# A change to a kernel

A Trainium2 kernel in raw Bass. Each change is traced through the code before it is run; then its result is given, and at the end why.

## The inputs

From the reference program:

~~~python
kernel_name = 'mk_recurrent_d1_jaxref_r8_1856e0'
~~~

The reference program's inputs, by name, type and shape:

~~~text
L0_attn_x: float32 [2, 1024, 512]
L0_attn_w_qkv: float32 [1536, 512]
L0_attn_b_qkv: float32 [1536]
L0_attn_w_out: float32 [512, 512]
L0_attn_b_out: float32 [512]
L0_ffn_w_gate: float32 [8, 170, 64]
L0_ffn_w_up: float32 [8, 170, 64]
L0_ffn_w_down: float32 [8, 64, 170]
~~~

## The kernel

This version passes the check below. Parts that the changes do not touch are left out, as marked.

~~~python
import concourse.bass as bass
from concourse import mybir
from contextlib import ExitStack
B, S, D, H = 2, 1024, 512, 32
HD = D // H
T = B * S
P = 128
KT = D // P
CH = 512
NCH = T // CH
TT = CH // P
OC = 8
HO, DO = 1366 // OC, D // OC
HID = OC * HO
HT = -(-HID // P)
GRP = HO // 2
EPS = 1e-5
TRIPLES = [(1, 2, 3), (1, 4, 5), (1, 7, 6), (2, 4, 6), (2, 5, 7), (3, 4, 7), (3, 6, 5)]
QH = 4
# ... lines 20 to 35 stand in the diff
def octonion():
    by = [[None] * OC for _ in range(OC)]
    by[0][0] = (0, 1.0)
    for i in range(1, OC):
        by[i][i] = (0, 1.0)
        by[i][0] = (i, 1.0)
        by[0][i] = (i, -1.0)
# ... lines 43 to 48 left out
QK0, V0, GU0, DN0 = 0, 2 * KT, 2 * KT + TT, 2 * KT + TT + 2 * HT
TILES = DN0 + TT
LAST = NCH - 1
LN_AT = [1, 2, 3, 6, 7]
LN_STEPS = 4 + 4 + 1 + 4 + 4
# ... lines 54 to 80 left out
STEPS = steps()
NST = len(STEPS)
COLS = [sum(w for _, _, w in blocks) for _, blocks in STEPS]
# ... lines 84 to 90 stand in the diff
PSLOTS = 5
LATE = [t % SLOTS for t in (QUADS - 3, QUADS - 2)]
def position(u, i):
# ... lines 94 to 96 left out
    if isinstance(u, int) and u == QUADS:
        return QUADS * NITEM - 1, (QUADS * NITEM - 1) % MRING
    return u * NITEM - 1 + i, (i - 1) % MRING
# ... lines 100 to 110 stand in the diff
    whole, done, out, spent = sum(m[3] for m in main) * (1 if lead else LAST_PACE), 0, [], 0
    for m in main:
        out.append(m[:3])
        done += m[3]
        while items and (spent + cost[0] / 2) * whole <= done * (sum(cost) + spent):
            spent += cost.pop(0)
# ... lines 117 to 127 stand in the diff
    r_scr = nc.dram_tensor("r_scr", [B, 2, NQ, QH, CH], f32, kind="Internal").ap()
    xf = x.rearrange("b s d -> (b s) d")
    outf = out.rearrange("b s d -> (b s) d")
    top = ExitStack()
    with top:
        def alloc(stack, name, shape, dt):
            return stack.enter_context(nc.sbuf_tensor(name, shape, dt))
        def sem(name):
            return top.enter_context(nc.semaphore(name))
        psum = top.enter_context(nc.psum_tensor("psum", [P, 8, CH], f32))
# ... lines 138 to 145 stand in the diff
        OH = alloc(top, "OH", [P, KT, D], f32r)
        OL = alloc(top, "OL", [P, KT, D], f32r)
        X16 = alloc(top, "X16", [P, 2, KT, CH], f16)
# ... lines 149 to 153 left out
        MG = alloc(ffn, "MG", [P, KT, 2, HID], f16)
        MD = alloc(ffn, "MD", [P, HT, D], f16)
# ... lines 156 to 165 left out
        s_const = sem("s_const")
        x_loaded = sem("x_loaded")
        x_tile_loaded = [sem(f"x_tile_loaded{i}") for i in range(TT)]
        w0_loaded = [sem(f"w0_loaded{i}") for i in range(KT)]
        w_loaded = [sem(f"w_loaded{i}") for i in range(4)]
        ffn_loaded = sem("ffn_loaded")
        bias_loaded = sem("bias_loaded")
# ... lines 173 to 181 left out
        asum_done = sem("asum_done")
        mean_ready = sem("mean_ready")
# ... lines 184 to 190 left out
        md_done = sem("md_done")
# ... lines 192 to 198 stand in the diff
        qk_stored = [sem(f"qk_stored{i}") for i in range(2)]
        v_stored = [sem(f"v_stored{i}") for i in range(2)]
        g_stored = [sem(f"g_stored{i}") for i in range(2)]
        def evacuated(c, p):
            return c * TILES + TILES + p + 1
# ... lines 204 to 273 left out
        one = ExitStack()
        with one:
            WH = alloc(one, "WH", [P, KT, 3 * D], f32r)
            WL = alloc(one, "WL", [P, KT, 3 * D], f32r)
            XH = alloc(one, "XH", [P, KT, CH], f32r)
            XL = alloc(one, "XL", [P, KT, CH], f32r)
# ... lines 280 to 282 left out
            wslot = [wraw[i // 2][:, i % 2 * KT * D:(i % 2 + 1) * KT * D].rearrange("p (t d) -> p t d", t=KT) for i in range(4)]
            NMDN = OC // 2 * ND
            MDn = wnat[:, 0:NMDN // 2].bitcast(bf16).rearrange("p (k i d) -> p k i d", k=OC // 2, i=OC)
# ... lines 286 to 292 stand in the diff
            var_eps = alloc(one, "var_eps", [P, TT], f32)
            std = alloc(one, "std", [P, TT], f32)
            rstd0 = alloc(one, "rstd0", [P, TT], f32)
            rstd = alloc(one, "rstd", [P, TT], f32)
# ... lines 297 to 304 stand in the diff
            NWT = 4 * KT
# ... lines 306 to 308 left out
            RING = 6
            def bank_of(p):
                return banks[2 + p % RING]
# ... lines 312 to 375 left out
            def _(sp):
                def load_weight(og):
                    src = w_qkv[og * D:(og + 1) * D, :] if og < 3 else w_out
                    sp.dma_start(wslot[og], src.rearrange("(t p) d -> p t d", p=P)).then_inc(w_loaded[og], 16)
# ... lines 380 to 388 stand in the diff
                def chunk(c):
                    sp.wait_ge(xt_done, c * KT + KT)
                    sp.dma_start(xin[:], xf[bass.ds((c + 1) * CH, CH), :].rearrange("(t p) d -> p t d", p=P)).then_inc(x_loaded, 16)
# ... lines 392 to 395 left out
                for kt in range(KT):
                    sp.dma_start(wslot[0][:, :, kt * P:(kt + 1) * P], w_qkv[0:D, kt * P:(kt + 1) * P].rearrange("(t p) d -> p t d", p=P)
                                 ).then_inc(w0_loaded[kt], 16)
# ... lines 399 to 403 left out
                for r in range(2):
# ... lines 405 to 415 stand in the diff
            @block.gpsimd
# ... lines 417 to 461 stand in the diff
                    act.wait_ge(tt_done, n + 1)
                    src = banks[n % 2].bitcast(bf16)[:, 0:OC * (GRP + 1)].rearrange("p (j g o) -> p j g o", g=2, o=GRP + 1)
                    nc.scalar.activation(TTs[:, w, jq * (OC // 2):(jq + 1) * (OC // 2), :].rearrange("p j (g o) -> p j g o", g=2),
                                         src[:, :, :, 0:GRP], ACT.Identity).then_inc(tt_copied, 1)
                def place_down(i):
                    for k in range(OC):
                        j, sign = OCT[k][i]
                        rows = slice(DO * (k % 2), DO * (k % 2 + 1))
                        nc.scalar.mul(MDn[rows, k // 2, i, :], dtern[rows, j, :], sign).then_inc(mdn_done, 1)
# ... lines 471 to 495 left out
                act.wait_ge(asum_done, 1)
                for w in range(2):
                    nc.scalar.activation(gtern[:, w].rearrange("p g j d -> p (g j d)"), GN[:, w].rearrange("p g j d -> p (g j d)"), ACT.Abs,
# ... lines 499 to 507 stand in the diff
                later = beside_of(0)
# ... lines 509 to 526 left out
            def _(dve):
                chain = [0]
                def link(ins):
                    chain[0] += 1
                    ins.then_inc(dve_prep, 1)
                    dve.wait_ge(dve_prep, chain[0])
# ... lines 533 to 541 stand in the diff
                        dve.wait_ge(v_stored[t % 2], c * (TT // 2 * 16) + t // 2 * 16 + 16)
                        nc.vector.tensor_tensor(v_stage[t % 2][:].rearrange("p (q d h) -> p q h d", q=NQ, h=QH),
                                                bank_of(V0 + t).rearrange("p (q h d) -> p q h d", q=NQ, h=QH),
                                                bv_row[:].rearrange("p (q h d) -> p q h d", q=NQ, h=QH), ALU.add).then_inc(evac_done, 1)
# ... lines 546 to 562 left out
                def low_weight(n):
                    dve.wait_ge(wh_done, n + 1)
                    og, kt, hi, lo = weight(n)
                    nc.vector.tensor_tensor(lo, banks[2 + n % RING], hi.bitcast(f32), ALU.subtract).then_inc(wl_done, 1)
# ... lines 567 to 569 left out
                    dve_split(dve, 0, kt)
# ... lines 571 to 576 stand in the diff
                link(nc.vector.tensor_tensor(gu_scale[:], mean[:, 0:1], mean[:, 1:2], ALU.mult))
                link(nc.vector.tensor_scalar(ffn_scale[:], gu_scale[:], mean[:, 2:3], 1.0 / (X_SCALE * X_SCALE * H_SCALE), ALU.mult, ALU.mult))
                link(nc.vector.tensor_scalar(nhalf[:], mean[:], -0.5, None, ALU.mult))
# ... lines 580 to 618 left out
            def _(pe):
# ... lines 620 to 650 left out
                def transpose_weight(n):
# ... lines 652 to 658 left out
                    for t in range(TT):
                        last = nc.tensor.transpose(banks[2 + n % RING][:, t * P:(t + 1) * P], wslot[og][:, t, kt * P:(kt + 1) * P], identf[:])
                    last.then_inc(wt_done, 1)
# ... lines 662 to 665 left out
                    pe_transpose(pe, 0, kt)
# ... lines 667 to 675 stand in the diff
                        return
                    pe.wait_ge(tern_gu, 2)
                    for n in range(2 * TT_AT.index(m), 2 * TT_AT.index(m) + 2):
# ... lines 679 to 681 left out
                        dst = banks[n % 2].bitcast(bf16)
# ... lines 683 to 721 left out
        two = ExitStack()
        with two:
            ffn.close()
            AH = [alloc(two, f"AH{i}", [P, KT, CH], f32r) for i in range(2)]
            AL = [alloc(two, f"AL{i}", [P, KT, CH], f32r) for i in range(2)]
# ... lines 727 to 748 stand in the diff
            xres = [[x[t // 2][:, t % 2, :] for t in range(TT)] for x in xhalf]
            q_ones = sem("q_ones")
            v_ones = sem("v_ones")
            stacked = [sem(f"stacked{i}") for i in range(SLOTS)]
            max_filled = sem("max_filled")
# ... lines 754 to 760 stand in the diff
            o_copied = sem("o_copied")
# ... lines 762 to 766 left out
            num_loaded = [sem(f"num_loaded{i}") for i in range(NCH)]
            rec_loaded = [sem(f"rec_loaded{i}") for i in range(2)]
            tok_loaded = [sem(f"tok_loaded{i}") for i in range(NCH)]
# ... lines 770 to 774 left out
            gated_done = sem("gated_done")
# ... lines 776 to 782 stand in the diff
            pv_bank = banks[6]
            gated_banks = [banks[i] for i in (0, 1, 2, 3, 6)]
# ... lines 785 to 798 left out
            def _(sp):
                def load(t, s, free):
# ... lines 801 to 815 stand in the diff
                                 ).then_inc(stacked[s], 16)
# ... lines 817 to 823 stand in the diff
                                 ).then_inc(o_stored[c], 16)
                def step(t, s, ahead, lead):
# ... lines 826 to 829 left out
                    if ahead:
# ... lines 831 to 838 stand in the diff
                sp_gated(sp, LAST)
# ... lines 840 to 903 left out
                for c in range(NCH):
                    for t in range(TT):
                        if c < NCH - 1:
                            sp.wait_ge(fin_done, c * TT + t + 1)
                        else:
                            sp.wait_ge(last_done, t + 1)
                        sp.dma_start(outf[c * CH + t * P:c * CH + (t + 1) * P, :], xres[c][t]).then_inc(fin_stored, 16)
                sp.wait_ge(fin_stored, NCH * TT * 16)
            @block.gpsimd
            def _(pool):
# ... lines 914 to 927 stand in the diff
                    for n in range(NST):
                        for pair in range(2):
# ... lines 930 to 939 stand in the diff
                    act.wait_ge(pv_done, t * NST + n + 1 + PSLOTS)
                    act.wait_ge(o_stored[c], t * 16 + 16)
                    nc.scalar.activation(osum[c][:], pv_bank, ACT.Copy).then_inc(o_copied, 1)
                act_gated(act, LAST, gated_bank, lambda p: None)
                def high(c):
# ... lines 945 to 958 left out
            def _(dve):
                def read_max(t, i, s):
                    at, bank = position(t, i)
# ... lines 962 to 968 stand in the diff
                    if n == 1 and masked_tile(qb, k0, keys):
                        dve.wait_ge(s_const, CONSTS)
                        dve.wait_ge(max_read, at - 1 + MRING)
                        nc.vector.tensor_tensor_reduce(out=mshown[at % 2][:, 0:keys], in0=m_bank[bank][:, 0:keys], in1=ahead[:, CH - keys:], scale=1.0,
                                                       scalar=LOWEST, op0=ALU.add, op1=ALU.max, accum_out=dst.rearrange("p h q -> p (h q)")
                                                       ).then_inc(max_read, 1)
                        return
                    nc.vector.tensor_reduce(dst, m_bank[bank][:, 0:n * keys].rearrange("p (n k) -> p n k", n=n), AX.X, ALU.max
                                            ).then_inc(max_read, 1)
                def parts(t, s):
                    dve.wait_ge(max_read, position(t, NITEM - 1)[0] + 1 + MRING)
# ... lines 980 to 990 stand in the diff
                        read_max(t, i, t)
                        if (t, i) == (0, NITEM - 1):
                            parts(0, 0)
# ... lines 994 to 1010 left out
                def low(c):
# ... lines 1012 to 1017 left out
                def finish(c):
                    dve.wait_ge(tok_loaded[c], (1 + TT // 2) * 16)
# ... lines 1020 to 1035 stand in the diff
                normalise(0)
                low(0)
# ... lines 1038 to 1041 left out
                for c in range(2):
                    dve.wait_ge(o_stored[c], QUADS * 16 + 16)
# ... lines 1044 to 1049 left out
            def _(pe):
                def fill_max(t, i, s):
                    at, bank = position(t, i)
                    if i == 0:
                        if isinstance(t, int) and t == 0:
                            pe.wait_ge(q_ones, SLOTS * 2 * 16)
                        pe.wait_ge(stacked[s], stack_uses(t, s))
# ... lines 1057 to 1065 stand in the diff
                    masked = masked_tile(qb, k0, keys) and n > 1
                    rows, half = slice(u * HALF, u * HALF + ROWS_MAX), slice(u * HALF, (u + 1) * HALF)
                    tile = m_bank[bank][:, 0:n * keys].rearrange("p (n k) -> p n k", n=n)
                    for hh in range(n):
                        last = nc.tensor.matmul(tile[:, hh, :], Qs[s][rows, pair + hh, qb * P:(qb + 1) * P], Ks[s][rows, pair + hh, k0:k0 + keys],
                                                start=(hh == 0), stop=not masked and hh == n - 1)
                    if masked:
                        for r in range(2):
                            last = nc.tensor.matmul(tile[:, :, keys - P:], unit[half, r], causal[half, r].unsqueeze(1).to_broadcast([HALF, n, P]),
                                                    start=False, stop=(r == 1))
# ... lines 1076 to 1081 stand in the diff
                            rows = slice(u * HALF, u * HALF + ROWS_ALL)
                            last = nc.tensor.matmul(s_bank[pair][:, u, at:at + cols], Ks[s][rows, pair, kb * P:(kb + 1) * P],
                                                    Qs[s][rows, pair, (c + 1) * CH - cols:(c + 1) * CH], start=(at == 0), stop=n not in DIAG)
                    if n in DIAG:
                        apart = max(blocks[-1][1] // P, 1)
                        for r in range(2):
                            for u in range(2):
                                half = slice(u * HALF, (u + 1) * HALF)
                                squares = s_bank[pair][:, u, :].rearrange("p (a q) -> p a q", q=P)[:, 0:(len(blocks) - 1) * apart + 1:apart, r * HALF:(r + 1) * HALF]
                                last = nc.tensor.matmul(squares, causal[half, r], unit[half, 0, 0:HALF].unsqueeze(1).to_broadcast([HALF, len(blocks), HALF]),
                                                        start=False, stop=(r == 1))
                    last.then_inc(s_filled, 1)
                def products(t, n, s):
                    c, blocks = STEPS[n]
                    pe.wait_ge(exp_done, t * (2 * NST) + 2 * n + 2 + 2)
                    if blocks[0][0] == 0 and not (isinstance(t, int) and t == 0 and c == 0):
                        pe.wait_ge(o_copied, t * 2 + c)
                    for kb, at, cols in blocks:
                        for h in range(QH):
                            last = nc.tensor.matmul(pv_bank[32 * h:32 * h + 32, CH - cols:CH], Vs[s][:, kb, h::QH],
# ... lines 1102 to 1108 stand in the diff
                        elif kind == "products":
                            products(t + a, b, (s + a) % SLOTS)
                        else:
                            fill_max(t + a, b, (s + a) % SLOTS)
                def free(c, p):
                    if p - GU0 >= FRING:
                        pe.wait_ge(evac_done, evacuated(c, p - FRING))
# ... lines 1116 to 1130 left out
                for c in range(NCH):
# ... lines 1132 to 1136 left out
                    for t in range(TT):
# ... lines 1138 to 1140 left out
                        for kt in range(KT):
                            nc.tensor.matmul(bank, high[:, kt, tok], OH[:, kt, :], start=(kt == 0), stop=False)
                            nc.tensor.matmul(bank, high[:, kt, tok], OL[:, kt, :], start=False, stop=False)
                            last = nc.tensor.matmul(bank, low[:, kt, tok], OH[:, kt, :], start=False, stop=(kt == KT - 1))
                        last.then_inc(proj_done, 1)
def alibi_parts():
    import numpy as np
# ... lines 1148 to 1156 stand in the diff
    import concourse.bacc as bacc
    from concourse.bass_utils import run_bass_kernel_spmd
    nc = bacc.Bacc("TRN2", target_bir_lowering=False, num_devices=1)
# ... lines 1160 to 1166 stand in the diff
    return r.results[0]["out"]
~~~

## The check

Each version is built for the chip and then run in the instruction-level simulator with its race detector on. The run must end, and the outputs must be finite and agree with the reference within bounds. A version can fail by a data race, a semaphore race, a deadlock, NaN or inf, wrong values, a read of memory that it has not written, or a refusal by the build. The simulator fills memory that was never written with NaN and refuses most reads of bytes that still belong to an earlier tile.

## Change 1, to the kernel above

~~~diff
--- before.py
+++ after.py
@@ -20,16 +20,19 @@
 NQ = H // QH
 QUADS = B * NQ
 KB = S // P
-TERM_Q = [0, 0, 1]
-TERM_K = [0, 1, 0]
-ROWS_QK = HD * len(TERM_Q)
-ROWS_MAX = ROWS_QK + 2
+ROWS_QK = 3 * HD
+ROWS_MAX = ROWS_QK + 3
 ROWS_ALL = ROWS_MAX + 2
 HALF = P // 2
 PAIRS = QH // 2
+QK_BOUND = 2.0 ** 13
+QK_LARGEST = 2.0 ** 7
+M_SCALE = 2.0 ** 15
+EXPONENT = 0x7F800000
+HALF_BIAS = 127 << 22
 SLOTS = 3
 INV_SCALE = 4.0
-MASKED = -1.0e9 * INV_SCALE
+MASKED = -1.0e9 * INV_SCALE * QK_LARGEST * QK_LARGEST
 LOWEST = -3.0e38
 X_SCALE = 256.0
 H_SCALE = 2.0 ** -19
@@ -84,7 +87,7 @@
 DIAG = [n for n, (c, blocks) in enumerate(STEPS) if blocks[0][0] >= 4 * c]
 ENDS = [max(n for n, st in enumerate(STEPS) if st[0] == c) for c in range(S // CH)]
 LEAD = 11
-CONSTS = 13
+CONSTS = 15
 PARTS_COST = 900
 LAST_PACE = 0.7
 LAG = 3
@@ -100,11 +103,11 @@
 def interleave(first, ahead, lead):
     main = []
     for n in range(NST):
-        main += [("scores", 0, (n, pair), COLS[n] + P * len(STEPS[n][1]) * (n in DIAG)) for pair in range(2)]
         if n >= LAG:
             main.append(("products", 0, n - LAG, 4 * COLS[n - LAG]))
         elif not first:
             main.append(("products", -1, NST + n - LAG, 4 * COLS[NST + n - LAG]))
+        main += [("scores", 0, (n, pair), COLS[n] + P * len(STEPS[n][1]) * (n in DIAG)) for pair in range(2)]
     items = [(1, i) for i in range(LEAD, NITEM)] if ahead else []
     items += [(2, i) for i in (range(LEAD) if lead else [ROWS_AT])] if ahead else []
     cost = [PARTS_COST if i == ROWS_AT else MAXT[i - (i > ROWS_AT)][3] * MAXT[i - (i > ROWS_AT)][5] + 64 for _, i in items]
@@ -117,11 +120,11 @@
             out.append(("maximum", *items.pop(0)))
     return out + [("maximum", *x) for x in items]
 def program(nc, x, w_qkv, b_qkv, w_out, b_out, w_gate, w_up, w_down, alibi, out):
-    f32, f32r, bf16, f16 = mybir.dt.float32, mybir.dt.float32r, mybir.dt.bfloat16, mybir.dt.float16
+    f32, f32r, bf16, f16, i32 = mybir.dt.float32, mybir.dt.float32r, mybir.dt.bfloat16, mybir.dt.float16, mybir.dt.int32
     ALU, ACT, AX = mybir.AluOpType, mybir.ActivationFunctionType, mybir.AxisListType
-    q_scr = nc.dram_tensor("q_scr", [B, 2, D, S], f32, kind="Internal").ap()
-    k_scr = nc.dram_tensor("k_scr", [B, 2, D, S], f32, kind="Internal").ap()
-    a_scr = nc.dram_tensor("a_scr", [H, 4, S], f32, kind="Internal").ap()
+    q_scr = nc.dram_tensor("q_scr", [B, 2, D, S], f16, kind="Internal").ap()
+    k_scr = nc.dram_tensor("k_scr", [B, 2, D, S], f16, kind="Internal").ap()
+    c_scr = nc.dram_tensor("c_scr", [ROWS_MAX - ROWS_QK, PAIRS, S], f16, kind="Internal").ap()
     v_scr = nc.dram_tensor("v_scr", [T, D], f32, kind="Internal").ap()
     g_scr = nc.dram_tensor("g_scr", [T, D], f32, kind="Internal").ap()
     o_scr = nc.dram_tensor("o_scr", [B, 2, NQ, P, CH], f32, kind="Internal").ap()
@@ -138,8 +141,10 @@
         banks = [psum[:, i, :] for i in range(8)]
         identf = alloc(top, "identf", [P, P], f32)
         identb = alloc(top, "identb", [P, P], bf16)
+        ident16 = alloc(top, "ident16", [P, P], f16)
         causal = alloc(top, "causal", [P, 2, P], bf16)
         unit = alloc(top, "unit", [P, 2, P], bf16)
+        exp_scale = alloc(top, "exp_scale", [P, 1], f32)
         ahead = alloc(top, "ahead", [P, CH], bf16)
         ones = alloc(top, "ones", [P, P], f32)
         primer = alloc(top, "primer", [P, 16], f32)
@@ -192,7 +197,9 @@
         tile_done = sem("tile_done")
         evac_done = sem("evac_done")
         q1_done = sem("q1_done")
-        alibi_kept = sem("alibi_kept")
+        scale_ready = sem("scale_ready")
+        c_stored = sem("c_stored")
+        q3_done = sem("q3_done")
         sig_done = sem("sig_done")
         hh_done = sem("hh_done")
         hl_done = sem("hl_done")
@@ -286,7 +293,8 @@
             TTs = wnat[:, NMDN // 2:NMDN // 2 + ND].bitcast(bf16).rearrange("p (w j o) -> p w j o", w=2, j=OC)
             dneg = MDn[:, 0]
             gneg = TTs[0:GRP, 1].rearrange("p j o -> p (j o)")[:, 0:NG // 2]
-            qk_stage = [alloc(one, f"qk_stage{i}", [P, 2, CH], f32r) for i in range(2)]
+            qk_stage = [alloc(one, f"qk_stage{i}", [P, 2, CH], f16) for i in range(2)]
+            rest = [alloc(one, f"rest{i}", [P, CH], f32) for i in range(2)]
             v_stage = [alloc(one, f"v_stage{i}", [P, D], f32) for i in range(2)]
             stats = alloc(one, "stats", [P, TT, 6], f32)
             moments = alloc(one, "moments", [P, TT, 2], f32)
@@ -297,8 +305,17 @@
             newton = alloc(one, "newton", [P, 2, TT], f32)
             bq_col = alloc(one, "bq_col", [P, 2 * KT], f32)
             bv_row = alloc(one, "bv_row", [P, D], f32)
-            asum = alloc(one, "asum", [P, 3], f32)
+            asum = alloc(one, "asum", [P, 7], f32)
             mean = alloc(one, "mean", [P, 3], f32)
+            bound = alloc(one, "bound", [P, 2], f32)
+            root = alloc(one, "root", [P, 2], f32)
+            qk_scale = alloc(one, "qk_scale", [P, 2], f32)
+            both = alloc(one, "both", [P, 1], f32)
+            inverse = alloc(one, "inverse", [P, 1], f32)
+            bs_col = alloc(one, "bs_col", [P, 2 * KT], f32)
+            c_rows = alloc(one, "c_rows", [P, (ROWS_MAX - ROWS_QK) * PAIRS * S // P], f16)
+            squares = [MD[:, KT * i:KT * (i + 1), :].rearrange("p k d -> p (k d)").bitcast(bf16) for i in range(2)]
+            bsquares = MD[:, 2 * KT, 0:2 * KT].bitcast(bf16)
             half = alloc(one, "half", [P, 3], f32)
             nhalf = alloc(one, "nhalf", [P, 3], f32)
             gu_scale = alloc(one, "gu_scale", [P, 1], f32)
@@ -380,9 +397,9 @@
                 def store_qkv(c):
                     for m in range(2 * KT):
                         scr = q_scr if m < KT else k_scr
-                        sp.wait_ge(evac_done, evacuated(c, QK0 + m))
+                        sp.wait_ge(q3_done, c * 2 * KT + m + 1 + 2)
                         sp.dma_start(scr[bass.ds(c // 2, 1), :, (m % KT) * P:(m % KT + 1) * P, bass.ds(c % 2 * CH, CH)].rearrange("a r p t -> p (a r) t"),
-                                     qk_stage[m % 2][:].bitcast(f32)).then_inc(qk_stored[m % 2], 16)
+                                     qk_stage[m % 2][:]).then_inc(qk_stored[m % 2], 16)
                     for t in range(TT):
                         sp.wait_ge(evac_done, evacuated(c, V0 + t))
                         sp.dma_start(v_scr[bass.ds(c * CH + t * P, P), :], v_stage[t % 2][:]).then_inc(v_stored[t % 2], 16)
@@ -405,11 +422,12 @@
                     sp.dma_start(DN[DO * r:DO * (r + 1)], w_down.rearrange("j o d -> o j d")).then_inc(ffn_loaded, 16)
                 for og in range(2, 4):
                     load_weight(og)
-                sp.dma_start(a_scr, alibi).then_inc(alibi_kept, 16)
+                sp.wait_ge(scale_ready, 2)
+                sp.dma_start(c_scr.rearrange("r p t -> (r p t)").rearrange("(a t) -> a t", a=P), c_rows[:]).then_inc(c_stored, 16)
                 with sp.Fori(0, LAST) as c:
                     chunk(c)
                 store_qkv(LAST)
-                sp.wait_ge(alibi_kept, 16)
+                sp.wait_ge(c_stored, 16)
                 for i in range(2):
                     sp.wait_ge(qk_stored[i], NCH * KT * 16 + 16)
                     sp.wait_ge(v_stored[i], NCH * TT // 2 * 16 + 16)
@@ -417,45 +435,57 @@
             def _(pool):
                 nc.gpsimd.memset(identf[:], 0.0).then_inc(s_const, 1)
                 nc.gpsimd.memset(identb[:], 0.0).then_inc(s_const, 1)
+                nc.gpsimd.memset(ident16[:], 0.0).then_inc(s_const, 1)
                 nc.gpsimd.memset(causal[:], 0.0).then_inc(s_const, 1)
                 nc.gpsimd.memset(unit[:], 0.0).then_inc(s_const, 1)
                 nc.gpsimd.memset(ones[:], 1.0).then_inc(s_const, 1)
                 nc.gpsimd.memset(ahead[:], 0.0).then_inc(s_const, 1)
-                pool.wait_ge(s_const, 6)
+                pool.wait_ge(s_const, 7)
                 nc.gpsimd.affine_select(out=identf[:], in_=identf[:], compare_op=ALU.not_equal, fill=1.0, base=0,
                                         pattern=[[-1, P]], channel_multiplier=1).then_inc(s_const, 1)
                 nc.gpsimd.affine_select(out=identb[:], in_=identb[:], compare_op=ALU.not_equal, fill=1.0, base=0,
                                         pattern=[[-1, P]], channel_multiplier=1).then_inc(s_const, 1)
+                nc.gpsimd.affine_select(out=ident16[:], in_=ident16[:], compare_op=ALU.not_equal, fill=1.0, base=0,
+                                        pattern=[[-1, P]], channel_multiplier=1).then_inc(s_const, 1)
                 for u in range(2):
                     rows = slice(u * HALF, (u + 1) * HALF)
-                    pool.wait_ge(s_const, 8 + 2 * u)
+                    pool.wait_ge(s_const, 10 + 2 * u)
                     nc.gpsimd.affine_select(out=causal[rows], in_=causal[rows], compare_op=ALU.is_ge, fill=MASKED, base=0,
                                             pattern=[[HALF, 2], [-1, P]], channel_multiplier=1).then_inc(s_const, 1)
-                    pool.wait_ge(s_const, 9 + 2 * u)
+                    pool.wait_ge(s_const, 11 + 2 * u)
                     nc.gpsimd.affine_select(out=unit[rows], in_=unit[rows], compare_op=ALU.not_equal, fill=1.0, base=0,
                                             pattern=[[HALF, 2], [-1, P]], channel_multiplier=1).then_inc(s_const, 1)
-                pool.wait_ge(s_const, 12)
+                pool.wait_ge(s_const, 14)
                 nc.gpsimd.affine_select(out=ahead[:], in_=ahead[:], compare_op=ALU.is_ge, fill=MASKED, base=CH - P,
                                         pattern=[[-1, CH]], channel_multiplier=1).then_inc(s_const, 1)
                 pool.dma_start(bq_col[:], b_qkv[0:2 * D].rearrange("(t p) -> p t", p=P),
                                allow_slow_non_contiguous=True).then_inc(bias_loaded, 16)
                 pool.dma_start(bv_row[:], b_qkv[2 * D:3 * D].partition_broadcast(P)).then_inc(bias_loaded, 16)
                 nc.gpsimd.memset(primer[:, 0:1], 0.0).then_inc(evac_done, TILES)
+                nc.gpsimd.memset(primer[:, 15:16], 0.0).then_inc(q3_done, 2)
                 for i in range(2):
                     for n, ring in enumerate((qk_stored, v_stored, g_stored)):
                         nc.gpsimd.memset(primer[:, 1 + 3 * i + n:2 + 3 * i + n], 0.0).then_inc(ring[i], 16)
+                def third(c):
+                    for m in range(2 * KT):
+                        pool.wait_ge(evac_done, evacuated(c, QK0 + m))
+                        nc.gpsimd.tensor_tensor(qk_stage[m % 2][:, 1, :], rest[m % 2][:], qk_stage[m % 2][:, 0, :],
+                                                ALU.subtract).then_inc(q3_done, 1)
+                third(0)
                 pool.wait_ge(mdn_done, OC * OC)
                 pool_gated(pool, 0)
                 with pool.Fori(1, LAST) as c:
+                    third(c)
                     pool_gated(pool, c)
+                third(LAST)
             @block.scalar
             def _(act):
                 def first(c, behind=lambda m: None):
                     for m in range(2 * KT):
                         act.wait_ge(tile_done, c * TILES + QK0 + m + 1)
-                        act.wait_ge(qk_stored[m % 2], c * (KT * 16) + m // 2 * 16 + 16)
-                        nc.scalar.activation(qk_stage[m % 2][:, 0, :], bank_of(QK0 + m), ACT.Identity,
-                                             bias=bq_col[:, m:m + 1]).then_inc(q1_done, 1)
+                        act.wait_ge(q3_done, c * 2 * KT + m + 1)
+                        nc.scalar.activation(rest[m % 2][:], bank_of(QK0 + m), ACT.Identity, bias=bs_col[:, m:m + 1],
+                                             scale=qk_scale[:, m // KT:m // KT + 1]).then_inc(q1_done, 1)
                         behind(m)
                 def copy_ternary(n):
                     w, jq = divmod(n, 2)
@@ -499,9 +529,17 @@
                                          accum_out=asum[0:GRP, w:w + 1]).then_inc(asum_done, 1)
                 nc.scalar.activation(dtern[0:DO].rearrange("p j d -> p (j d)"), DN[0:DO].rearrange("p j d -> p (j d)"), ACT.Abs,
                                      accum_out=asum[0:DO, 2:3]).then_inc(asum_done, 1)
+                for kt in range(KT):
+                    act.wait_ge(w0_loaded[kt], 16)
+                act.wait_ge(w_loaded[1], 16)
+                act.wait_ge(bias_loaded, 32)
+                for i in range(2):
+                    nc.scalar.activation(squares[i], wslot[i].rearrange("p t d -> p (t d)"), ACT.Square, accum_out=asum[:, 3 + i:4 + i]).then_inc(asum_done, 1)
+                    nc.scalar.activation(bsquares[:, KT * i:KT * (i + 1)], bq_col[:, KT * i:KT * (i + 1)], ACT.Square,
+                                         accum_out=asum[:, 5 + i:6 + i]).then_inc(asum_done, 1)
                 for n in range(KT, NWT):
                     high_weight(n)
-                act.wait_ge(bias_loaded, 32)
+                act.wait_ge(scale_ready, 1)
                 first(0, behind_first)
                 for i in range(KT, ACT_DOWN):
                     place_down(i)
@@ -533,9 +571,8 @@
                 def qkv(c, behind=lambda m: None):
                     for m in range(2 * KT):
                         dve.wait_ge(q1_done, c * 2 * KT + m + 1)
-                        nc.vector.scalar_tensor_tensor(out=qk_stage[m % 2][:, 1, :], in0=bank_of(QK0 + m), scalar=bq_col[:, m:m + 1],
-                                                       in1=qk_stage[m % 2][:, 0, :].bitcast(f32), op0=ALU.add, op1=ALU.subtract
-                                                       ).then_inc(evac_done, 1)
+                        dve.wait_ge(qk_stored[m % 2], c * (KT * 16) + m // 2 * 16 + 16)
+                        nc.vector.tensor_copy(qk_stage[m % 2][:, 0, :], rest[m % 2][:]).then_inc(evac_done, 1)
                         behind(m)
                     for t in range(TT):
                         dve.wait_ge(tile_done, c * TILES + V0 + t + 1)
@@ -571,6 +608,18 @@
                 for n in range(KT, NWT):
                     low_weight(n)
                 dve.wait_ge(mean_ready, 1)
+                link(nc.vector.tensor_scalar(bound[:], banks[0][:, 3:5], (D + 1) / QK_BOUND ** 2, QK_LARGEST ** -2, ALU.mult, ALU.max))
+                link(nc.vector.reciprocal(root[:], bound[:]))
+                link(nc.vector.tensor_scalar(bound[:].bitcast(i32), root[:].bitcast(i32), 1, None, ALU.logical_shift_right))
+                link(nc.vector.tensor_scalar(root[:].bitcast(i32), bound[:].bitcast(i32), HALF_BIAS, None, ALU.add))
+                link(nc.vector.tensor_scalar(qk_scale[:].bitcast(i32), root[:].bitcast(i32), EXPONENT, None, ALU.bitwise_and))
+                for i in range(2):
+                    nc.vector.tensor_scalar(bs_col[:, KT * i:KT * (i + 1)], bq_col[:, KT * i:KT * (i + 1)], qk_scale[:, i:i + 1], None, ALU.mult)
+                link(nc.vector.tensor_tensor(both[:], qk_scale[:, 0:1], qk_scale[:, 1:2], ALU.mult))
+                link(nc.vector.reciprocal(inverse[:], both[:]))
+                nc.vector.tensor_scalar(c_rows[:], ones[:, 0:c_rows.shape[-1]], both[:, 0:1], None, ALU.mult).then_inc(scale_ready, 1)
+                link(nc.vector.tensor_scalar(root[:, 0:1], inverse[:], 1.0625 / INV_SCALE, None, ALU.mult))
+                nc.vector.tensor_scalar(exp_scale[:].bitcast(i32), root[:, 0:1].bitcast(i32), EXPONENT, None, ALU.bitwise_and).then_inc(scale_ready, 1)
                 link(nc.vector.tensor_scalar(mean[:], banks[0][:, 0:3], 1.0 / (OC * HO * DO), None, ALU.mult))
                 nc.vector.tensor_scalar(half[:], mean[:], 0.5, None, ALU.mult)
                 nc.vector.tensor_scalar(sig_scale[:], mean[:, 0:1], 1.0 / X_SCALE, None, ALU.mult)
@@ -667,9 +716,10 @@
                 for n in range(KT, NWT):
                     transpose_weight(n)
                     if n == 3 * KT:
-                        pe.wait_ge(asum_done, 4)
+                        pe.wait_ge(asum_done, 8)
                         pe.wait_ge(xl_done, 2 * KT)
-                        nc.tensor.matmul(banks[0][:, 0:3], ones[:], asum[:], start=True, stop=True).then_inc(mean_ready, 1)
+                        nc.tensor.matmul(banks[0][:, 0:5], ones[:], asum[:, 0:5], start=True, stop=False)
+                        nc.tensor.matmul(banks[0][:, 3:5], ones[:], asum[:, 5:7], start=False, stop=True).then_inc(mean_ready, 1)
                 pe.wait_ge(wl_done, NWT)
                 def transpose_ternary(m):
                     if m not in TT_AT:
@@ -727,22 +777,22 @@
             chunk_room = [alloc(two, f"chunk_room{i}", [P, KT, CH], f32) for i in range(4)]
             bo_row = alloc(two, "bo_row", [P, D], f32)
             den = alloc(two, "den", [P, NCH, P], f32)
-            Qs = [alloc(two, f"Qs{i}", [P, PAIRS, S], f32r) for i in range(SLOTS)]
-            Ks = [alloc(two, f"Ks{i}", [P, PAIRS, S], f32r) for i in range(SLOTS)]
+            QKs = [alloc(two, f"QKs{i}", [P, 2, PAIRS, S], f16) for i in range(SLOTS)]
+            Qs, Ks = ([x[:, i] for x in QKs] for i in range(2))
+            spare = [alloc(two, f"spare{i}", [P, KT, CH], f32) for i in range(3)]
             Vs = [alloc(two, f"Vs{i}", [P, KB, 2 * QH * HD], f32) for i in range(SLOTS)]
             probs = [alloc(two, f"probs{i}", [P, QH, CH], f32) for i in range(PSLOTS - 1)]
             probs.append(X16[:].rearrange("p a k t -> p (a k t)").bitcast(f32).rearrange("p (h t) -> p h t", h=QH))
             mx = [alloc(two, f"mx{i}", [P, 2, PAIRS, KB], f32) for i in range(2)]
             mx2 = [alloc(two, f"mx2{i}", [P, 2, PAIRS, KB // 2], f32) for i in range(2)]
             mshown = [alloc(two, f"mshown{i}", [P, CH], bf16) for i in range(2)]
-            mparts = alloc(two, "mparts", [P, 2, 2, 2, PAIRS * KB], f32r)
-            mrows = alloc(two, "mrows", [2 * QH * KB, P], f32)
+            mparts = alloc(two, "mparts", [P, 2, 2, PAIRS * KB], f16)
+            mrows = alloc(two, "mrows", [2 * QH * KB, P], f16)
             osum = [alloc(two, f"osum{i}", [P, CH], f32) for i in range(2)]
-            late = [x[i][:].rearrange("p h t -> p (h t)").bitcast(f32).rearrange("p (k t) -> p k t", k=KT) for i in LATE for x in (Qs, Ks)]
-            last = [x[(QUADS - 1) % SLOTS][:].rearrange("p h t -> p (h t)").bitcast(f32).rearrange("p (k t) -> p k t", k=KT) for x in (Qs, Ks)]
+            late = [QKs[i][:].rearrange("p a h t -> p (a h t)").bitcast(f32).rearrange("p (k t) -> p k t", k=KT) for i in LATE + [(QUADS - 1) % SLOTS]]
             num = [chunk_room[0][:], chunk_room[1][:], chunk_room[2][:], probs[2][:]]
-            rec = late[2:4]
-            gate = late[0:2] + last
+            rec = [spare[1][:], spare[2][:]]
+            gate = [spare[0][:]] + late
             v_room = [Vs[i][:].rearrange("p k c -> p (k c)").rearrange("p (t d) -> p t d", d=D) for i in LATE]
             xhalf = [[x[:, t:t + 2, :] for t in (0, 2)] for x in (chunk_room[3], probs[0], probs[1])]
             xhalf.insert(1, v_room)
@@ -754,7 +804,6 @@
             max_read = sem("max_read")
             max_step = sem("max_step")
             m_stacked = sem("m_stacked")
-            parts_filled = sem("parts_filled")
             s_filled = sem("s_filled")
             exp_done = sem("exp_done")
             pv_done = sem("pv_done")
@@ -776,7 +825,7 @@
             fin_done = sem("fin_done")
             last_done = sem("last_done")
             fin_stored = sem("fin_stored")
-            NLOAD = 2 * 2 * len(TERM_Q) + 3
+            NLOAD = 2 * (4 + 1) + 1
             MSTEP = 3
             s_bank = [psum[:, 0:2, :], psum[:, 2:4, :]]
             m_bank = [banks[4], banks[5], banks[7]]
@@ -801,15 +850,17 @@
                     if free:
                         sp.wait_ge(s_filled, (t - SLOTS) * (2 * NST) + 2 * NST)
                     b, hq = t // NQ, t % NQ
-                    for n, (qp, kp) in enumerate(zip(TERM_Q, TERM_K)):
-                        for dst, scr, part in ((Qs, q_scr, qp), (Ks, k_scr, kp)):
-                            heads = scr[bass.ds(b, 1), part, bass.ds(hq * (QH * HD), QH * HD)].rearrange("a (p u d) t -> u d (a p) t", u=2, d=HD)
-                            for u in range(2):
-                                rows = slice(u * HALF + n * HD, u * HALF + (n + 1) * HD)
-                                sp.dma_start(dst[s][rows].bitcast(f32), heads[u]).then_inc(stacked[s], 16)
-                    slopes = a_scr[bass.ds(hq * QH, QH)].rearrange("(p u) r t -> u r p t", u=2)
+                    for dst, scr, split in ((Qs, q_scr, 0), (Ks, k_scr, HD)):
+                        heads = scr[bass.ds(b, 1), :, bass.ds(hq * (QH * HD), QH * HD)].rearrange("a r (p u d) t -> u r d (a p) t", u=2, d=HD)
+                        for u in range(2):
+                            twice = dst[s][u * HALF + split:u * HALF + split + 2 * HD]
+                            once = 2 * HD - 2 * split
+                            for r in range(2):
+                                sp.dma_start(twice[r * HD:(r + 1) * HD], heads[u, r]).then_inc(stacked[s], 16)
+                            sp.dma_start(dst[s][u * HALF + once:u * HALF + once + HD], heads[u, 0]).then_inc(stacked[s], 16)
+                    slopes = alibi[bass.ds(hq * QH, QH)].rearrange("(p u) r t -> u r p t", u=2)
                     for u in range(2):
-                        sp.dma_start(Ks[s][u * HALF + ROWS_QK:u * HALF + ROWS_ALL].bitcast(f32), slopes[u]).then_inc(stacked[s], 16)
+                        sp.dma_start(Ks[s][u * HALF + ROWS_QK:u * HALF + ROWS_ALL], slopes[u]).then_inc(stacked[s], 16)
                     if free:
                         sp.wait_ge(pv_done, (t - SLOTS) * NST + NST + PSLOTS)
                     sp.dma_start(Vs[s][:, :, 0:QH * HD], v_scr[bass.ds(b * S, S), bass.ds(hq * (QH * HD), QH * HD)].rearrange("(k p) c -> p k c", p=P)
@@ -817,7 +868,7 @@
                 def maximum(t, s):
                     sp.wait_ge(max_read, position(t + 1, ROWS_AT)[0] + 1 + MRING)
                     for u in range(2):
-                        sp.dma_start(Qs[s][u * HALF + ROWS_MAX:u * HALF + ROWS_ALL].bitcast(f32), mrows[u * QH * KB:(u + 1) * QH * KB]).then_inc(m_stacked, 16)
+                        sp.dma_start(Qs[s][u * HALF + ROWS_MAX:u * HALF + ROWS_ALL], mrows[u * QH * KB:(u + 1) * QH * KB]).then_inc(m_stacked, 16)
                 def store(t, c):
                     sp.wait_ge(o_copied, t * 2 + c + 1)
                     sp.dma_start(o_scr[bass.ds(t // NQ, 1), c, bass.ds(t % NQ, 1)].rearrange("a b p t -> p (a b) t"), osum[c][:]
@@ -831,8 +882,7 @@
                         maximum(t + 1, (s + 1) % SLOTS)
                 for i in range(SLOTS):
                     for u in range(2):
-                        sp.dma_start(Qs[i][u * HALF + ROWS_QK:u * HALF + ROWS_MAX].bitcast(f32), a_scr[0:PAIRS, 2:4].rearrange("p r t -> r p t")
-                                     ).then_inc(q_ones, 16)
+                        sp.dma_start(Qs[i][u * HALF + ROWS_QK:u * HALF + ROWS_MAX], c_scr).then_inc(q_ones, 16)
                 for i in range(SLOTS):
                     load(i, i, False)
                 maximum(0, 0)
@@ -914,14 +964,13 @@
                 for n, (ring, count) in enumerate(((exp_done, 2), (max_read, MRING), (pv_done, PSLOTS), (m_stacked, 32),
                                                    (o_stored[0], 16), (o_stored[1], 16))):
                     nc.gpsimd.memset(primer[:, n:n + 1], 0.0).then_inc(ring, count)
-                nc.gpsimd.memset(mparts[:, 1].bitcast(f32), 0.0).then_inc(parts_filled, 1)
                 for i in range(SLOTS):
                     nc.gpsimd.memset(Vs[i][:, :, QH * HD:], 1.0).then_inc(v_ones, 1)
                 pool_gated(pool, LAST)
                 for c in range(NCH - 1):
                     for t in range(TT):
                         pool.wait_ge(gated_done, c * TT + t + 1)
-                        nc.gpsimd.tensor_tensor(xres[c][t], osum[t % 2][:], xres[c][t], ALU.add).then_inc(fin_done, 1)
+                        nc.gpsimd.tensor_tensor(xres[c][t], gate[c][:, t, :], xres[c][t], ALU.add).then_inc(fin_done, 1)
             @block.scalar
             def _(act):
                 def step(t, first, beside=lambda n: None):
@@ -930,10 +979,10 @@
                             act.wait_ge(s_filled, t * (2 * NST) + 2 * n + pair + 1)
                             act.wait_ge(pv_done, t * NST + n + 1)
                             nc.scalar.activation(probs[n % PSLOTS][:, 2 * pair:2 * pair + 2, 0:COLS[n]], s_bank[pair][:, :, 0:COLS[n]],
-                                                 ACT.Exp, scale=1.0 / INV_SCALE).then_inc(exp_done, 1)
-                        if n == LAG - 1 and not first:
+                                                 ACT.Exp, scale=exp_scale[:, 0:1]).then_inc(exp_done, 1)
+                        if n == LAG - 2 and not first:
                             copy_out(t - 1, 1, ENDS[1])
-                        if n == ENDS[0] + LAG:
+                        if n == ENDS[0] + LAG - 1:
                             copy_out(t, 0, ENDS[0])
                         beside(n)
                 def copy_out(t, c, n):
@@ -962,7 +1011,7 @@
                     dve.wait_ge(max_filled, at + 1)
                     if i == ROWS_AT:
                         dve.wait_ge(m_stacked, t * 32)
-                        nc.vector.tensor_copy(mrows[:], m_bank[bank][0:2 * QH * KB, 0:P]).then_inc(max_read, 1)
+                        nc.vector.tensor_copy(mrows[:], m_bank[bank][0:2 * QH * KB, 0:P // 2].bitcast(f16)).then_inc(max_read, 1)
                         return
                     qb, u, pair, n, k0, keys = MAXT[i - (i > ROWS_AT)]
                     dst = mx[s][:, u, pair:pair + n, qb:qb + 1] if k0 == 0 else mx2[s][:, u, pair:pair + n, qb - 4:qb - 3]
@@ -980,11 +1029,11 @@
                     back = mx[s][:].rearrange("p u h q -> p (u h) q")[:, :, 4:8]
                     nc.vector.tensor_tensor(back, back, mx2[s][:].rearrange("p u h q -> p (u h) q"), ALU.max).then_inc(max_step, 1)
                     found = mx[s][:].rearrange("p u h q -> p u (h q)")
-                    high, low = (mparts[:, 0, :, r, :] for r in range(2))
+                    high, low = (mparts[:, :, r, :] for r in range(2))
                     dve.wait_ge(max_step, t * MSTEP + 1)
-                    nc.vector.tensor_scalar(high, found, -1.0, None, ALU.mult).then_inc(max_step, 1)
+                    nc.vector.tensor_scalar(high, found, -1.0 / M_SCALE, None, ALU.mult).then_inc(max_step, 1)
                     dve.wait_ge(max_step, t * MSTEP + 2)
-                    nc.vector.scalar_tensor_tensor(out=low, in0=found, scalar=-1.0, in1=high.bitcast(f32), op0=ALU.mult,
+                    nc.vector.scalar_tensor_tensor(out=low, in0=found, scalar=-1.0 / M_SCALE, in1=high, op0=ALU.mult,
                                                    op1=ALU.subtract).then_inc(max_step, 1)
                 def beside(p):
                     for t, i in early_beside(p):
@@ -1020,16 +1069,14 @@
                     for t in range(TT):
                         n = c * TT + t
                         dve.wait_ge(proj_done, n + 1)
-                        if n >= 2 + (NCH - 1) * TT:
-                            dve.wait_ge(last_done, n - 1 - (NCH - 1) * TT)
-                        elif n >= 2:
-                            dve.wait_ge(fin_done, n - 1)
+                        if n >= 2:
+                            dve.wait_ge(gated_done, n - 1)
                         nc.vector.tensor_tensor(osum[t % 2][:], banks[TT * (c % 2) + t], bo_row[:], ALU.add).then_inc(proj_read, 1)
                         dve.wait_ge(proj_read, n + 1)
-                        nc.vector.tensor_tensor(osum[t % 2][:], osum[t % 2][:], gate[c][:, t, :], ALU.mult).then_inc(gated_done, 1)
+                        nc.vector.tensor_tensor(gate[c][:, t, :], osum[t % 2][:], gate[c][:, t, :], ALU.mult).then_inc(gated_done, 1)
                         if c == NCH - 1:
                             dve.wait_ge(gated_done, n + 1)
-                            nc.vector.tensor_tensor(xres[c][t], osum[t % 2][:], xres[c][t], ALU.add).then_inc(last_done, 1)
+                            nc.vector.tensor_tensor(xres[c][t], gate[c][:, t, :], xres[c][t], ALU.add).then_inc(last_done, 1)
                 invert(0)
                 invert(1)
                 dve.wait_ge(bo_loaded, 16)
@@ -1057,9 +1104,7 @@
                     pe.wait_ge(max_read, at + 1)
                     if i == ROWS_AT:
                         pe.wait_ge(max_step, t * MSTEP)
-                        if isinstance(t, int) and t == 1:
-                            pe.wait_ge(parts_filled, 1)
-                        nc.tensor.transpose(m_bank[bank][:, 0:P], mparts[:].rearrange("p f u r n -> p (f u r n)").bitcast(f32), identf[:]
+                        nc.tensor.transpose(m_bank[bank][0:2 * QH * KB, 0:P // 2].bitcast(f16), mparts[:].rearrange("p u r n -> p (u r n)"), ident16[:]
                                             ).then_inc(max_filled, 1)
                         return
                     qb, u, pair, n, k0, keys = MAXT[i - (i > ROWS_AT)]
@@ -1076,6 +1121,8 @@
                     last.then_inc(max_filled, 1)
                 def scores(t, n, pair, s):
                     c, blocks = STEPS[n]
+                    if n == 0 and pair == 0:
+                        pe.wait_ge(m_stacked, t * 32 + 64)
                     pe.wait_ge(exp_done, t * (2 * NST) + 2 * n + pair + 1)
                     for kb, at, cols in blocks:
                         for u in range(2):
@@ -1102,7 +1149,6 @@
                                                     probs[n % PSLOTS][:, h, at:at + cols], start=(kb == 0), stop=(kb == 4 * c + 3))
                     last.then_inc(pv_done, 1)
                 def step(t, s, ahead, lead):
-                    pe.wait_ge(m_stacked, t * 32 + 64)
                     for kind, a, b in interleave(isinstance(t, int) and t == 0, ahead, lead):
                         if kind == "scores":
                             scores(t, *b, s)
@@ -1148,9 +1194,12 @@
     m = np.arange(1, H + 1, dtype=np.float32) * np.float32(8 / H)
     slopes = np.float32(1.0) / np.power(np.float32(2.0), m)
     rest = slopes[:, None] * np.arange(1 - S, 1, dtype=np.float32)[None, :] * np.float32(INV_SCALE)
-    high = (rest.view(np.uint32) & np.uint32(0xFFFFF000)).view(np.float32)
-    one = np.ones((H, S), np.float32)
-    return np.ascontiguousarray(np.stack([high, rest - high, one, one], axis=1))
+    parts = []
+    for _ in range(3):
+        parts.append(rest.astype(np.float16))
+        rest = rest - parts[-1].astype(np.float32)
+    parts += [np.full((H, S), M_SCALE, np.float16)] * 2
+    return np.ascontiguousarray(np.stack(parts, axis=1))
 _INS = ["L0_attn_x", "L0_attn_w_qkv", "L0_attn_b_qkv", "L0_attn_w_out", "L0_attn_b_out", "L0_ffn_w_gate", "L0_ffn_w_up", "L0_ffn_w_down"]
 def kernel(**inputs):
     import numpy as np
@@ -1160,7 +1209,7 @@
     arrays = {f"in_{name}": np.ascontiguousarray(inputs[name]) for name in _INS}
     args = [nc.dram_tensor(n, a.shape, mybir.dt.from_np(a.dtype), kind="ExternalInput").ap() for n, a in arrays.items()]
     arrays["alibi"] = alibi_parts()
-    alibi = nc.dram_tensor("alibi", arrays["alibi"].shape, mybir.dt.float32, kind="ExternalInput").ap()
+    alibi = nc.dram_tensor("alibi", arrays["alibi"].shape, mybir.dt.float16, kind="ExternalInput").ap()
     out = nc.dram_tensor("out", (B, S, D), mybir.dt.float32, kind="ExternalOutput").ap()
     program(nc, *args, alibi, out)
     r = run_bass_kernel_spmd(nc, [arrays], core_ids=[0])
~~~

### Trace

**Step 1, the hunks in order.**
- Constants: `ROWS_QK` = 48, `ROWS_MAX` = 51, `ROWS_ALL` = 53; `CONSTS` goes 13 → 15; `MASKED` is scaled.
- `interleave`: products now precede scores within a step.
- DRAM scratch: q/k in f16, `a_scr` gone, `c_scr` new.
- New constants `ident16` and `exp_scale`; new semaphores `scale_ready`, `c_stored`, `q3_done`.
- Stage one: `qk_stage` in f16, new `rest`, `asum` widened to 7, scale tiles, and `squares`/`bsquares` laid over `MD`.
- SP: the store waits on `q3_done`; `c_rows` goes to `c_scr`.
- Pool: `third`. ACT: writes `rest`, computes squares. DVE: f16 copy and scale derivation. PE: two mean matmuls in bank 0.
- Stage two: `QKs` in f16, `late`/`rec`/`gate` moved, `mparts` in f16, `parts_filled` removed, `NLOAD` rewritten, `load` rewritten.
- Tail: exp scale as a pointer, `copy_out` points moved, a f16 transpose, the `m_stacked` wait moved, `alibi` as five f16 rows.

**Step 2, constants on Pool.** Seven memsets reach 7. `identf`, `identb` and `ident16` selects reach 10. The halves wait 10, 11, then 12, 13, and `ahead` waits 14 and makes 15. This equals `CONSTS = 15`.

**Step 3, the rest/stage ring.** Can ACT overwrite `rest[m % 2]` too early? ACT waits `q3_done >= c*8 + m + 1`. The primer gives 2, so at c=0, m=2 the wait is 3, which is `third` of m=0 finished. At c=3, m=7 the wait is 32, which is 30 thirds, up to m=5 of the last chunk. The DVE read of `rest` precedes `third`, through `evac_done`. DVE writes part 0 only after `qk_stored[m % 2] >= c*64 + m//2*16 + 16`: m=2 needs 32, primer plus store 0. The store needs `q3_done >= c*8+m+1+2`, exactly that item. The reuse of the ring is ordered by these waits.

**Step 4, Pool order.** `third(0)` comes before `pool.wait_ge(mdn_done, OC * OC)`, while ACT places down blocks during and after `first(0, behind_first)`. Since `third(0)` is not behind that wait, ACT is released. Parts of the ACT loop are left out, so nothing further is claimed there.

**Step 5, the scale.** Are the sums complete before the matmul? There were 4 increments; ACT adds 2 per i, so 8, and PE waits `pe.wait_ge(asum_done, 8)`. Matmul one starts columns 0:5, matmul two adds into 3:5 with `start=False`; the Trainium skill on PSUM says that adds where the bit is set, which the first set. DVE reads after `mean_ready`. For bound 2^-14 the reciprocal is 2^14, bits 141<<23; the shift and `HALF_BIAS` give (141+127)<<22 = 134<<23, that is 2^7. The add goes through fp32 and may lose low bits, and the mask keeps only the exponent. `bs_col` is unlinked, but ACT's `scale_ready` increment sits on a later DVE instruction, behind two links that wait for later DVE results.

**Step 6, new readers of `wslot`.** ACT squares read slots 0 and 1 after `w0_loaded` (all four), `w_loaded[1]` and `bias_loaded` 32. Anything that follows `mean_ready` follows `asum_done` 8, hence these reads. The unseen writers of `MD` are not judged.

**Step 7, rows loaded into a slot.** Q has split 0: hi at 0:16, lo at 16:32, hi at 32:48. K has split 16: hi at 16:32, lo at 32:48, `once` = 0 so hi at 0:16. The pairings are hi·hi, lo·hi, hi·lo. `slopes[u]` is five rows at 48:53, matching `alibi`. Contents are right.

**Step 8, how many DMAs raise `stacked[s]`?** In the new `load`, each (dst, u) issues two DMAs from `for r in range(2)` and one for `once`: 3. Two dst and two u give 12. The slopes give 2, and the `Vs` DMA ends in `.then_inc(stacked[s], 16)`: total 15, or 240. The old code had 3 × 2 × 2 + 2 + 1 = 15, and `NLOAD = 2 * 2 * len(TERM_Q) + 3` was 15. The new line is `NLOAD = 2 * (4 + 1) + 1` = 11. That counts four DMAs per u for both tensors, where the printed code issues six.

**Step 9, does the wait still cover the load?** PE has `pe.wait_ge(stacked[s], stack_uses(t, s))`. The body of `stack_uses` is not printed; `NLOAD` is the per-load count that agreed with 15 before. On that reading the first use waits 176 while 240 will arrive. Fifteen DMAs on one slot are issued by `load(i, i, False)` with no wait between them, so any mix of their increments reaches 176. The skill's DMA page states that completion is not FIFO per issuing engine and that a shared semaphore's intermediate value does not tell which bytes have landed.

**Step 10, the bytes exposed.** Even with completion in issue order, the first eleven are Q u=0 (3), Q u=1 (3), K u=0 (3) and two of K u=1. K u=1 `once` (rows 64:80), both slopes and V are then still open. `fill_max` reads `Ks[s][rows, ...]` over 51 rows of each half, so K hi rows and slope rows are read unordered with their writes. On the second use 352 is wanted, 240 already stand from the first, so 7 of the new 15 suffice. No other printed wait of PE names these DMAs: `q_ones` covers only rows 48:51 of Q. A smaller threshold cannot hang.

**Step 11, remaining places.** The transpose output is 64 rows by 128 f16 in 64 fp32 words, and `mparts` has 2·2·16 = 64 columns, all written, so `parts_filled` has no purpose left. The `m_stacked` wait moved to the first score of a step, before the first read of rows 51:53 by scores; `fill_max` reads only up to 51. `gate[c]` now holds the gated product, and Pool's wait on `gated_done` matches it; `osum` reuse waits `gated_done >= n - 1`.

**Step 12, weighing.** The count of 11 against 15 is met at the first fill of slot 0 on every schedule. The wait itself can be met by differing increments before PE reads, so a semaphore race is the forecast; the data race on `Ks` follows directly and is the nearest alternative.

Verdict before the run: it fails with a semaphore race (chance of passing: 8 in 100).

### Result

The version failed with a semaphore race.

~~~text
SemaphoreRace: PE (I-6542) waits for semaphore $152 stacked0 >= 176, which can be met by SP (I-3110) (incremented it to 16), SP (I-3111) (incremented it to 32), SP (I-3112) (incremented it to 48), SP (I-3113) (incremented it to 64), SP (I-3114) (incremented it to 80), SP (I-3115) (incremented it to 96), SP (I-3116) (incremented it to 112), SP (I-3117) (incremented it to 128), SP (I-3118) (incremented it to 144), SP (I-3119) (incremented it to 160), SP (I-3120) (incremented it to 176) and also by SP (I-3114) (incremented it to 80), SP (I-3115) (incremented it to 96), SP (I-3116) (incremented it to 112), SP (I-3117) (incremented it to 128), SP (I-3118) (incremented it to 144), SP (I-3119) (incremented it to 160), SP (I-3120) (incremented it to 176), SP (I-3121) (incremented it to 192), SP (I-3122) (incremented it to 208), SP (I-3123) (incremented it to 224), SP (I-3124) (incremented it to 
~~~

## Trying a fix

Steps 8 and 9 found this fault: `stacked0 >= 176` is `NLOAD` 11 times 16, while `load` issues 15 DMAs, so later SP increments (I-3121 and on, text cut) can meet PE's wait I-6542. The repair counts six q/k DMAs per half.

~~~diff
--- before.py
+++ after.py
@@ -826,5 +826,5 @@
             last_done = sem("last_done")
             fin_stored = sem("fin_stored")
-            NLOAD = 2 * (4 + 1) + 1
+            NLOAD = 2 * (6 + 1) + 1
             MSTEP = 3
             s_bank = [psum[:, 0:2, :], psum[:, 2:4, :]]
~~~

With `NLOAD` at 15, the first wait likely asks for 240, the sum of all increments of one load, so no subset can meet it and every row has landed. The count equals what is issued, so no deadlock is added. The remaining risk is a second fault in the relocated `gate`, `rec` and `late` buffers, whose load waits are partly left out, or in the new scale path and its accuracy. Chance of passing: 80 in 100.

The patched version passed the check.

The run confirms that with `NLOAD` = 15 the whole check passes, races and values included; the patched version was not run on a chip. The patch cures the fault: the wait asks for what one load adds. It gives up only the early start that the short count allowed, and keeps the f16 change whole. That the first wait asks for 240 rests on the left-out `stack_uses`, as the forecast's "likely" says.

## Why change 1 failed

Where the increments are those of DMAs not yet waited for, a wait for at least a count races with an increment that it did not count, unless that increment is ordered after the wait or after the increments that the wait counted. Here the last four DMAs of the load are ordered after neither, so the wait must count everything that the loads into the slot have added up to that use. Before the change, `NLOAD` took its count from `len(TERM_Q)`, the list over which `load` looped, so the two agreed; the change replaced both and only the constant came out short. A chip could give wrong values: by the Trainium skill's DMA page, an intermediate value does not tell which bytes have landed, so PE may read K or slope rows early. No chip run shows it.

The trace in hindsight. The forecast was right. Step 8 decided it with its count of DMAs against `NLOAD`, and it holds. Step 9 took 176 for the first wait on an unprinted `stack_uses`; the message confirms it for `stacked0`. The second-use figure in step 10, 352 − 240 = 112, 7 increments, is not run. The `Ks` data race of steps 10 and 12 follows from the same count, and the patched version's run reports none. Step 4 rested partly on left-out ACT lines, and step 6 left the unseen writers of `MD` unjudged.

To carry over. When a load is split into a different number of DMAs that share one semaphore, count the `then_inc` calls again and compare with the constant behind the wait; too small a constant gives an early pass, not a hang.
